# A change to a kernel

A Trainium2 kernel in Tile for eight cores. Each change is traced through the code before it is run; then its result is given, and at the end why.

## The inputs

From the reference program:

~~~python
kernel_name = 'mk_conv_seq_d2_conv_nhwc64_677f05'
~~~

The reference program's inputs, by name, type and shape, before any split over the cores:

~~~text
x: bfloat16 [4, 256, 256, 64]
L0_conv_g1: bfloat16 [64]
L0_conv_b1: bfloat16 [64]
L0_conv_g2: bfloat16 [64]
L0_conv_b2: bfloat16 [64]
L0_conv_w_te: bfloat16 [64, 128]
L0_conv_b_te: bfloat16 [128]
L0_conv_w_fc: bfloat16 [256, 256]
L0_conv_b_fc: bfloat16 [256]
L0_conv_w_tp: bfloat16 [128, 64]
L0_conv_b_tp: bfloat16 [64]
L0_conv_w_fe: bfloat16 [64, 128]
L0_conv_b_fe: bfloat16 [128]
L0_conv_w_dw: bfloat16 [3, 3, 1, 128]
L0_conv_b_dw: bfloat16 [128]
L0_conv_w_fp: bfloat16 [128, 64]
L0_conv_b_fp: bfloat16 [64]
L1_conv_w_real: bfloat16 [64, 128, 128]
L1_conv_w_imag: bfloat16 [64, 128, 128]
~~~

## The kernel

This version passes the check below.

~~~python
import numpy as np
import ml_dtypes
from concourse import mybir, bass
from concourse.libnrt import PhysicalAddress, get_dma_mask_from_physical, logical_to_physical_core_id
from concourse.kernels.custom_comms.operand import DstId, remote_transfer
BF = mybir.dt.bfloat16
F32 = mybir.dt.float32
ALU = mybir.AluOpType
AF = mybir.ActivationFunctionType
N = 256
TWO_PI = 2.0 * np.pi
def input_shard_spec():
    return {
        "x": (("core_a", "core_b"), None, None, None),
        "L1_conv_w_real": (("core_a", "core_b", "hbm"), None, None),
        "L1_conv_w_imag": (("core_a", "core_b", "hbm"), None, None),
    }
def parity_consts(p):
    n = np.arange(N)
    j = np.arange(64)
    hf = []
    for pp in (1 - p, p):
        ang = TWO_PI * np.outer(n, 2 * j + pp) / N
        m = np.concatenate([np.cos(ang), -np.sin(ang)], axis=1)
        if pp == 0:
            m[:, 0] = 1.0
            m[:, 64] = (-1.0) ** n
        hf.append(m)
    perm = np.concatenate([n[0::2], n[1::2]])
    wrow = (n + 128 * p) % N
    m = n[:128]
    sg = 1 - 2 * p
    ev, od = TWO_PI * np.outer(m, n[0::2]) / N, TWO_PI * np.outer(m, n[1::2]) / N
    ce, se, co, so = np.cos(ev), np.sin(ev), sg * np.cos(od), sg * np.sin(od)
    r1, r2, i1, i2 = (np.zeros((N, 258)) for _ in range(4))
    if p == 0:
        q = np.arange(128)
        a = TWO_PI * np.outer(n, q) / N
        r1[:, :128], i1[:, :128] = np.cos(a), -np.sin(a)
        r2[:, 128:256], i2[:, 128:256] = np.cos(a), -np.sin(a)
        r1[:, 256] = (-1.0) ** n
        r2[:, 257] = (-1.0) ** n
    else:
        a = TWO_PI * np.outer(n, n) / N
        r1[:, :256], r2[:, :256] = np.cos(a), np.sin(a)
        i1[:, :256], i2[:, :256] = -np.sin(a), np.cos(a)
    r1, r2, i1, i2 = (v[wrow] for v in (r1, r2, i1, i2))
    muu, muv, mvu, mvv = (np.zeros((258, N)) for _ in range(4))
    if p == 0:
        for k in range(1, 128):
            muu[k, k] += 0.5
            mvv[k, k] += 0.5
            muu[k, N - k] += 0.5
            mvv[k, N - k] += -0.5
            muv[128 + k, k] += -0.5
            mvu[128 + k, k] += 0.5
            muv[128 + k, N - k] += 0.5
            mvu[128 + k, N - k] += 0.5
        muu[0, 0] = 0.5
        muu[256, 128] = 0.5
        mvu[128, 0] = 0.5
        mvu[257, 128] = 0.5
    else:
        muu[:256] = np.eye(N)
        mvv[:256] = np.eye(N)
    muu, muv, mvu, mvv = (v[:, perm] for v in (muu, muv, mvu, mvv))
    w0 = 128 * p
    win = np.concatenate([(w0 - 1 + np.arange(130)) % N, (w0 + 127 + np.arange(130)) % N])
    a = TWO_PI * np.outer(n, win) / N
    ic, is_ = np.cos(a)[perm] / N, np.sin(a)[perm] / N
    ih = []
    for pp in (p, 1 - p):
        a = TWO_PI * np.outer(2 * j + pp, n) / N
        m = np.concatenate([np.cos(a), -np.sin(a)], axis=0) / N
        if pp == 0:
            m[0] = 1.0 / N
            m[64] = (-1.0) ** n / N
        ih.append(m)
    mask = np.ones((128, 2))
    mask[:, p] = 0.0
    ind = {}
    for name, left, right in (("first", p == 0, False), ("last", False, p == 1), ("mid", False, False)):
        t = np.zeros((73, N))
        for dy in range(3):
            for dx in range(3):
                row = t[dy * 3 + dx]
                if dy == 0:
                    row[0] = 1
                if dy == 2:
                    row[N - 1] = 1
                if (dx == 0 and left) or (dx == 2 and right):
                    row[:] = 1
        t[64:73] = t[:9]
        ind[name] = t
    delta = np.zeros((1, 258))
    dlt = np.zeros((1, 128))
    if p == 0:
        delta[0, 0] = 1.0
        dlt[0, 0] = float(N * N)
    return dict(hfo=hf[0], hf=hf[1], ce=ce, se=se, co=co, so=so, r1=r1, r2=r2, i1=i1, i2=i2, muu=muu, muv=muv, mvu=mvu, mvv=mvv, ic=ic, is_=is_, ih0=ih[0],
                ih1=ih[1], mask=mask, ind_first=ind["first"], ind_last=ind["last"],
                ind_mid=np.tile(ind["mid"][:, [0, N - 1]], (1, 2)), delta=delta, dlt=dlt)
def common_consts():
    n = np.arange(N)
    c = {"ident": np.eye(128)}
    cc = np.eye(64) - 1.0 / 64
    c["cc2"] = np.concatenate([cc, cc], axis=1)
    ma = np.zeros((N, N))
    for t in range(N):
        for d in range(-12, 13):
            ma[t, min(max(t + d, 0), N - 1)] += 1.0 / 25
    f = np.exp(-1j * TWO_PI * np.outer(np.arange(128), n) / N) @ (np.eye(N) - ma)
    c["rfa"] = np.concatenate([f.real, f.imag], axis=1)
    c["rfb"] = np.concatenate([-f.imag, f.real], axis=1)
    k = np.arange(128)
    ir = 2 * np.cos(TWO_PI * np.outer(k, n) / N) / N
    ii = -2 * np.sin(TWO_PI * np.outer(k, n) / N) / N
    ir[0], ii[0] = 1.0 / N, 0.0
    c["irr"], c["iri"] = ir, ii
    c["mat"] = ma.T
    return c
class Packed:
    def __init__(self, mats):
        self.at, blocks, off = {}, [], 0
        for name, m in mats.items():
            rows, cols = m.shape
            places = []
            for r in range(0, rows, 128):
                b = np.zeros((128, cols))
                part = m[r:r + 128]
                b[: part.shape[0]] = part
                blocks.append(b)
                places.append((off, part.shape[0]))
                off += cols
            self.at[name] = (places, cols)
        self.cols = off
        self.data = np.concatenate(blocks, axis=1).astype(ml_dtypes.bfloat16)
    def get(self, tile, name, part=0, c0=0, c1=None):
        places, cols = self.at[name]
        off, rows = places[part]
        c1 = cols if c1 is None else c1
        return tile[0:rows, off + c0:off + c1]
NAMES_H = ("hfo", "hf")
NAMES_B = ("ce", "se", "co", "so", "r1", "r2", "i1", "i2", "muu", "muv", "mvu", "mvv", "ic", "is_", "delta", "dlt")
NAMES_C = ("ih0", "ih1", "mask", "ind_first", "ind_last", "ind_mid")
def arm_route(arm, r):
    lg = arm.logical - arm.logical % 8 + r
    phys = logical_to_physical_core_id(lg, arm.node_id_4 & 1, trn_type="TRN2")
    return PhysicalAddress.from_phys(phys), get_dma_mask_from_physical(arm.pa.phys, phys)
def arrivals_at_0(arm):
    tot = 0
    for r in range(1, 8):
        lg = arm.logical - arm.logical % 8 + r
        phys = logical_to_physical_core_id(lg, arm.node_id_4 & 1, trn_type="TRN2")
        tot += bin(get_dma_mask_from_physical(phys, arm.pa.phys)).count("1")
    return tot
def halves(mask):
    es = [e for e in range(16) if mask >> e & 1]
    h = len(es) // 2
    return sum(1 << e for e in es[:h]), sum(1 << e for e in es[h:])
KB = 1024
def kernel(tc, ins, outs):
    nc = tc.nc
    out = outs[0]
    x = ins["x"]
    W = {k.replace("L0_conv_", ""): v for k, v in ins.items()}
    POOL = mybir.EngineType.Pool
    V, A, G, T, S = nc.vector, nc.scalar, nc.gpsimd, nc.tensor, nc.sync
    pcs = [parity_consts(p) for p in range(2)]
    pb = [Packed({k: pc[k] for k in NAMES_B}) for pc in pcs]
    ph = [Packed({k: pc[k] for k in NAMES_H}) for pc in pcs]
    pcc = [Packed({k: pc[k] for k in NAMES_C}) for pc in pcs]
    cm = common_consts()
    pm = Packed({k: cm[k] for k in ("ident", "cc2")})
    pa = Packed({k: cm[k] for k in ("rfa", "rfb", "irr", "iri", "mat")})
    d_b = nc.inline_tensor(np.stack([q.data for q in pb]), name="par_b")
    d_c = nc.inline_tensor(np.stack([q.data for q in pcc]), name="par_c")
    d_h = nc.inline_tensor(np.stack([q.data for q in ph]), name="par_h")
    d_m = nc.inline_tensor(pm.data, name="com_m")
    d_a = nc.inline_tensor(pa.data, name="com_a")
    PB, PC, PH = pb[0], pcc[0], ph[0]
    a_all = nc.dram_tensor("a_all", [8, 128, 4096], BF)
    par = S.partition_id() % 2
    with (
        tc.sbuf_pool(name="cst", bufs=1) as cst,
        tc.sbuf_pool(name="big", bufs=1) as big,
    ):
        up = lambda v: v + -v % 32
        O_X, O_UV, O_A = 0, 0, 0
        O_GO, O_GR, O_GS = 48 * KB, 64 * KB, 80 * KB
        O_LN1 = 96 * KB
        O_FZ, O_GT = 96 * KB, 110 * KB
        O_X1 = 122 * KB
        O_AP = O_X1
        O_CB = up(O_X1 + 33280)
        O_RECV = up(O_CB + 2 * PB.cols)
        O_END = up(O_RECV + 4 * 4160)
        O_P = 64 * KB
        O_X2, O_O = 64 * KB, 80 * KB
        O_S = up(O_P + 33280)
        O_NRM = O_S + 2 * 8800
        O_RING = O_CB
        O_TREE = O_END
        O_GD = O_TREE + 6 * KB
        assert O_NRM + 8192 <= O_X1
        fixed = lambda shape, name, off, dt=BF: big.tile(shape, dt, name=name, offset=off)
        ring = [fixed([128, 7, 512], f"ring{q}", O_RING + q * 7 * KB) for q in range(4)]
        recv = [fixed([128, 130, 16], f"recv{q}", O_RECV + q * 4160) for q in range(4)]
        xs = [fixed([128, 128, 64], f"x{h}", O_X + h * 16 * KB) for h in range(2)]
        go = fixed([128, 64, 128], "go", O_GO)
        gr = fixed([128, 64, 128], "gr", O_GR)
        gs = fixed([128, 64, 128], "gs", O_GS)
        cbt = fixed([128, PB.cols], "cbt", O_CB)
        hft = fixed([128, PH.cols], "hft", O_GT + 2 * KB)
        par_a = A.partition_id() % 2
        for half in range(2):
            for h in range(2):
                eng, pr_ = (S, par) if h == 0 else (A, par_a)
                eng.dma_start(out=xs[h][:, half * 64:half * 64 + 64, :],
                              in_=x[0, h * 128:h * 128 + 128, bass.ds(pr_ * 128 + half * 64, 64), :])
        S.dma_start(out=hft[:], in_=d_h[bass.ds(par, 1), :, :].rearrange("o p f -> (o p) f"))
        cmt = cst.tile([128, pm.cols], BF, name="cmt")
        S.dma_start(out=cmt[:], in_=d_m[:, :])
        cct = cst.tile([128, PC.cols], BF, name="cct")
        cat = fixed([128, pa.cols], "cat", O_AP)
        S.dma_start(out=cat[:], in_=d_a[:, :])
        wri = [fixed([128, 8, 128], f"wri{i}", O_AP + 2 * pa.cols + i * 2 * KB) for i in range(2)]
        S.dma_start(out=wri[0][:], in_=ins["L1_conv_w_real"][:, :, :].rearrange("c m k -> m c k"))
        S.dma_start(out=wri[1][:], in_=ins["L1_conv_w_imag"][:, :, :].rearrange("c m k -> m c k"))
        O_Q = O_AP + 2 * pa.cols + 4 * KB
        O_AL = O_Q + 2 * KB
        assert O_AL + 8 * KB <= O_CB, O_AL
        aloc = fixed([128, 2, 8, 256], "aloc", O_AL)
        def col(name, n):
            t = cst.tile([n, 1], BF, name="c_" + name)
            S.dma_start(out=t[:], in_=W[name][:].rearrange("(p o) -> p o", o=1))
            return t
        g1, b1, g2, b2 = (col(k, 64) for k in ("g1", "b1", "g2", "b2"))
        b_te, b_dw = col("b_te", 128), col("b_dw", 128)
        w_te = fixed([64, 128], "w_te", O_AP + 24320)
        S.dma_start(out=w_te[:], in_=W["w_te"][:, :])
        w_fe = fixed([64, 128], "w_fe", O_AP + 24576)
        S.dma_start(out=w_fe[:], in_=W["w_fe"][:, :])
        w_fc = fixed([128, 2, 256], "w_fc", O_AP + 23296)
        S.dma_start(out=w_fc[:], in_=W["w_fc"][:, :].rearrange("(a p) n -> p a n", p=128))
        w_tp = cst.tile([128, 2, 64], BF, name="w_tp")
        S.dma_start(out=w_tp[:, 0, :], in_=W["w_tp"][:, :])
        w_fp = cst.tile([128, 64], BF, name="w_fp")
        S.dma_start(out=w_fp[:], in_=W["w_fp"][:, :])
        b_fc = cst.tile([128, 2], BF, name="b_fc")
        S.dma_start(out=b_fc[:], in_=W["b_fc"][:].rearrange("(a p) -> p a", p=128))
        b_tp = cst.tile([1, 64], BF, name="b_tp")
        S.dma_start(out=b_tp[:], in_=W["b_tp"][:].rearrange("(o c) -> o c", o=1))
        b_fp = cst.tile([128, 64], BF, name="b_fp")
        S.dma_start(out=b_fp[:], in_=W["b_fp"][:].partition_broadcast(128))
        w_dwb = fixed([128, 9, 128], "w_dwb", O_AP + 18944)
        S.dma_start(out=w_dwb[:], in_=W["w_dw"][:, :, :, :].rearrange("a b o c -> (a b o) c").partition_broadcast(128))
        w_dw9 = fixed([128, 128], "w_dw9", O_AP + 21248)
        V.memset(w_dw9[:], 0.0)
        for lo in (0, 64):
            S.dma_start(out=w_dw9[lo:lo + 9, :], in_=W["w_dw"][:, :, :, :].rearrange("a b o c -> (a b o) c"))
        b_fe9 = fixed([128, 128], "b_fe9", O_AP + 21504)
        S.dma_start(out=b_fe9[:], in_=W["b_fe"][:].partition_broadcast(128))
        S.dma_start(out=cbt[:], in_=d_b[bass.ds(par, 1), :, :].rearrange("o p f -> (o p) f"))
        S.dma_start(out=cct[:], in_=d_c[bass.ds(par, 1), :, :].rearrange("o p f -> (o p) f"))
        ident = pm.get(cmt, "ident")
        cc2 = pm.get(cmt, "cc2")
        with tc.collective(replica_groups=[list(range(8))], shared_outs=[a_all[:, :, :]] + [r[:] for r in recv] + [gr[:]],
                           sems=7) as cc:
            def rsum(xv, nn, shp, o1, o2, tagname):
                t1 = fixed([128] + shp + [32], "t1" + tagname, o1)
                V.tensor_tensor(out=t1[:], in0=xv(0, 32), in1=xv(32, 64), op=ALU.add)
                ix = (slice(None),) * (1 + len(shp))
                t2 = fixed([128] + shp + [16], "t2" + tagname, o2)
                V.tensor_tensor(out=t2[:], in0=t1[ix + (slice(0, 16),)], in1=t1[ix + (slice(16, 32),)], op=ALU.add)
                return t2
            def rstd(s1, s2, shp, eps, r2, v):
                V.scalar_tensor_tensor(out=v[:], in0=s1[:], scalar=-1.0 / 64, in1=s1[:], op0=ALU.mult, op1=ALU.mult)
                V.tensor_tensor(out=v[:], in0=v[:], in1=s2[:], op=ALU.add)
                V.tensor_scalar(out=v[:], in0=v[:], scalar1=1.0 / 64, scalar2=eps, op0=ALU.mult, op1=ALU.add)
                A.activation(out=v[:], in_=v[:], func=AF.Sqrt)
                V.reciprocal(out=v[:], in_=v[:])
                ix = (slice(None),) * (1 + len(shp))
                V.tensor_copy(out=r2[:], in_=v[ix + (None,)].to_broadcast([128] + shp + [2]))
            EPS = 1e-3
            for half in range(2):
                for h in range(2):
                    nm = f"_{half}{h}"
                    xt = xs[h]
                    wsl = slice(half * 64, half * 64 + 64)
                    xv = lambda a, b: xt[:, wsl, a:b]
                    sq = fixed([128, 64, 64], "sq" + nm, O_LN1)
                    A.activation(out=sq[:], in_=xt[:, wsl, :], func=AF.Square)
                    s1 = fixed([128, 64], "s1" + nm, O_GT + 4 * KB + h * 256, F32)
                    s2 = fixed([128, 64], "s2" + nm, O_GT + 4 * KB + 512 + h * 256, F32)
                    ta = rsum(xv, 64, [64], O_LN1 + 8 * KB, O_LN1 + 12 * KB, "a" + nm)
                    V.tensor_reduce(out=s1[:], in_=ta[:], axis=mybir.AxisListType.X, op=ALU.add)
                    tb = rsum(lambda a, b: sq[:, :, a:b], 64, [64], O_GO, O_GO + 4 * KB, "b" + nm)
                    V.tensor_reduce(out=s2[:], in_=tb[:], axis=mybir.AxisListType.X, op=ALU.add)
                    r2 = fixed([128, 64, 2], "r2" + nm, O_GT + 5 * KB + h * 256)
                    rstd(s1, s2, [64], EPS, r2, fixed([128, 64], "v" + nm, O_GT + 5 * KB + 512 + h * 256, F32))
                    v4 = xt[:, wsl, :].rearrange("p w (a b) -> p w a b", b=2)
                    last = V.tensor_tensor(out=v4, in0=v4, in1=r2[:, :, None, :].to_broadcast([128, 64, 32, 2]), op=ALU.mult)
            with tc.psum_pool(name="ps_a", bufs=1, reuse_waits="tile") as ps:
                for c in range(8):
                    pq = ps.tile([128, 512], F32, name=f"pq{c}", tag="pq", bufs=2)
                    T.matmul(pq[:], lhsT=wri[0][:, c, :], rhs=pa.get(cat, "rfa"), start=True, stop=False)
                    T.matmul(pq[:], lhsT=wri[1][:, c, :], rhs=pa.get(cat, "rfb"), start=False, stop=True)
                    q = fixed([128, 2, 256], f"q{c}", O_Q + (c % 2) * KB)
                    A.copy(out=q[:].rearrange("p a b -> p (a b)"), in_=pq[:])
                    pf = ps.tile([128, 2, 256], F32, name=f"pf{c}", tag="pq", bufs=2)
                    for tt in range(2):
                        T.matmul(pf[:, tt, :], lhsT=ident, rhs=pa.get(cat, "mat", tt), start=True, stop=False)
                        T.matmul(pf[:, tt, :], lhsT=q[:, 0, tt * 128:tt * 128 + 128], rhs=pa.get(cat, "irr"), start=False, stop=False)
                        T.matmul(pf[:, tt, :], lhsT=q[:, 1, tt * 128:tt * 128 + 128], rhs=pa.get(cat, "iri"), start=False, stop=True)
                    A.copy(out=aloc[:, :, c, :], in_=pf[:])
                for side, (nm, dst) in enumerate((("hfo", gs), ("hf", go))):
                    for c4 in range(16):
                        pt = ps.tile([128, 4, 2, 64], F32, name=f"ph{side}{c4}", tag="ph", bufs=4)
                        for ci in range(4):
                            c = c4 * 4 + ci
                            for h in range(2):
                                T.matmul(pt[:, ci, :, :], lhsT=xs[h][:, :, c], rhs=PH.get(hft, nm, h), start=h == 0, stop=h == 1)
                        for ri in range(2):
                            d = dst[:, :, ri * 64 + c4 * 4:ri * 64 + c4 * 4 + 4].rearrange("p s c -> p c s")
                            if ri:
                                V.tensor_copy(out=d, in_=pt[:, :, ri, :])
                            else:
                                A.copy(out=d, in_=pt[:, :, ri, :])
                    if side == 0:
                        for hh in range(2):
                            ss = slice(hh * 32, hh * 32 + 32)
                            for arm in tc.SwitchCoreId([POOL], n=256):
                                pa_, mask = arm_route(arm, (arm.logical % 8) ^ 1)
                                assert mask == 0xFFFF
                                cc.remote_dma_fused([remote_transfer(
                                    dst_ids=[DstId(rid=pa_.rid, pnc=pa_.pnc)], dma_engine_mask=mask, remote_sem=cc.sems[5 + hh].sem,
                                    src=gs[:, ss].rearrange("p s f -> p (s f)"), dst=gr[:, ss].rearrange("p s f -> p (s f)"))])
            inc = cc.remote_dma_broadcast_einops(a_all[:, :, :], aloc[:].rearrange("p a c t -> p (a c t)"), remote_sem=cc.sems[0],
                                                 repeat="R p f -> S R p f")
            for hh in range(2):
                cc.wait_inc(cc.sems[5 + hh], 16, acquire=[gr[:, hh * 32:hh * 32 + 32]])
            cc.wait_inc(cc.sems[0], inc, acquire=[a_all[:, :, :]])
            with tc.issue_after(last.ins):
                with tc.psum_pool(name="ps_w", bufs=1) as ps:
                    gte = fixed([64, 128], "gte", O_AP + 24832)
                    V.tensor_scalar(out=gte[:], in0=w_te[:], scalar1=g1[:, 0:1], scalar2=None, op0=ALU.mult)
                    gfe = fixed([64, 128], "gfe", O_AP + 25088)
                    V.tensor_scalar(out=gfe[:], in0=w_fe[:], scalar1=g2[:, 0:1], scalar2=None, op0=ALU.mult)
                    p0 = ps.tile([128, 512], F32, name="pw0")
                    T.matmul(p0[:, 0:64], lhsT=gte[:], rhs=cc2[:, 0:64], start=True, stop=True)
                    et = fixed([128, 64], "et", O_AP + 25344)
                    V.tensor_copy(out=et[:], in_=p0[:, 0:64])
                    p1 = ps.tile([128, 512], F32, name="pw1")
                    T.matmul(p1[0:64, 0:256], lhsT=et[:], rhs=w_fc[:, 0, :], start=True, stop=True)
                    T.matmul(p1[64:128, 0:256], lhsT=et[:], rhs=w_fc[:, 1, :], start=True, stop=True)
                    wpm = cst.tile([128, 2, 256], BF, name="wpm")
                    V.tensor_copy(out=wpm[:, 0, :], in_=p1[:, 0:256])
                    V.tensor_copy(out=wpm[0:64, 1, :], in_=p1[0:64, 0:256])
                    V.tensor_scalar(out=wpm[64:128, 1, :], in0=p1[64:128, 0:256], scalar1=-1.0, scalar2=None, op0=ALU.mult)
                    p2 = ps.tile([128, 512], F32, name="pw2")
                    T.matmul(p2[:, 0:1], lhsT=w_te[:], rhs=b1[:], start=True, stop=True)
                    bte = cst.tile([128, 1], BF, name="bte")
                    V.tensor_tensor(out=bte[:], in0=p2[:, 0:1], in1=b_te[:], op=ALU.add)
                    p3 = ps.tile([128, 512], F32, name="pw3")
                    T.matmul(p3[0:1, 0:256], lhsT=bte[:], rhs=w_fc[:, 0, :], start=True, stop=True)
                    bdc = cst.tile([1, 256], BF, name="bdc")
                    V.tensor_scalar(out=bdc[:], in0=p3[0:1, 0:256], scalar1=float(N * N), scalar2=None, op0=ALU.mult)
                    bfc = cst.tile([128, 2], F32, name="bfc")
                    V.tensor_copy(out=bfc[:], in_=b_fc[:])
                    V.tensor_scalar(out=w_tp[:, 1, :], in0=w_tp[:, 0, :], scalar1=-1.0, scalar2=None, op0=ALU.mult)
                    p4 = ps.tile([128, 512], F32, name="pw4")
                    T.matmul(p4[:, 0:128], lhsT=cc2[0:64, :], rhs=gfe[:], start=True, stop=True)
                    e2 = fixed([128, 128], "e2", O_AP + 21760, F32)
                    V.tensor_copy(out=e2[:], in_=p4[:, 0:128])
                    wc = cst.tile([128, 3, 3, 128], BF, name="wc")
                    for kind, (lo, hi) in enumerate(((0, 1), (1, 2), (2, 0))):
                        for dy in range(3):
                            V.tensor_tensor(out=wc[0:64, kind, dy, :], in0=e2[0:64, :], in1=w_dwb[0:64, dy * 3 + lo, :], op=ALU.mult)
                            V.tensor_tensor(out=wc[64:128, kind, dy, :], in0=e2[64:128, :], in1=w_dwb[64:128, dy * 3 + hi, :], op=ALU.mult)
                    p5 = ps.tile([128, 512], F32, name="pw5")
                    b2x = fixed([64, 128], "b2x", O_AP + 23040)
                    V.tensor_copy(out=b2x[:], in_=b2[:, 0:1].to_broadcast([64, 128]))
                    T.matmul(p5[:, 0:128], lhsT=b2x[:], rhs=w_fe[:], start=True, stop=True)
                    bp9 = fixed([128, 128], "bp9", O_AP + 22272, F32)
                    V.tensor_tensor(out=bp9[:], in0=p5[:, 0:128], in1=b_fe9[:], op=ALU.add)
                    wb9 = fixed([128, 128], "wb9", O_AP + 22784)
                    V.tensor_tensor(out=wb9[:], in0=bp9[:], in1=w_dw9[:], op=ALU.mult)
                    corr = cst.tile([128, 128], BF, name="corr")
                    V.tensor_scalar(out=corr[:], in0=wb9[:], scalar1=-1.0, scalar2=None, op0=ALU.mult)
                    ones = cst.tile([64, 1], BF, name="ones")
                    V.memset(ones[:], 1.0)
                    p6 = ps.tile([128, 512], F32, name="pw6")
                    T.matmul(p6[:, 0:1], lhsT=wb9[0:64, :], rhs=ones[:], start=True, stop=True)
                    dbias = cst.tile([128, 1], F32, name="dbias")
                    V.tensor_tensor(out=dbias[:], in0=p6[:, 0:1], in1=b_dw[:], op=ALU.add)
            x1 = fixed([128, 2, 130, 64], "x1", O_X1)
            parx = S.partition_id() % 2
            for tt in range(2):
                rows = slice(tt * 128, tt * 128 + 128)
                S.dma_start(out=x1[:, tt, 0:1, :], in_=x[0, rows, bass.ds(parx * 127, 1), :])
                S.dma_start(out=x1[:, tt, 1:129, :], in_=x[0, rows, bass.ds(parx * 128, 128), :])
                S.dma_start(out=x1[:, tt, 129:130, :], in_=x[0, rows, bass.ds(parx * 127 + 128, 1), :])
            uv = fixed([128, 2, 64, 3, 64], "uv", O_UV)
            uvx = cst.tile([128, 3, 2, 64], BF, name="uvx")
            groups = [[0]] + [list(range(s, min(s + 2, 64))) for s in range(1, 64, 2)]
            gts = {}
            def butterfly(s8):
                g = fixed([128, 2, 8, 192], f"gt{s8}", O_GT + (s8 % 2) * 6 * KB)
                ss = slice(s8 * 8, s8 * 8 + 8)
                for i, op in enumerate((ALU.add, ALU.subtract)):
                    V.tensor_tensor(out=g[:, i, :, 0:128], in0=go[:, ss], in1=gr[:, ss], op=op)
                V.tensor_scalar(out=g[:, :, :, 128:192], in0=g[:, :, :, 0:64], scalar1=-1.0, scalar2=None, op0=ALU.mult)
                gts[s8] = g
            with tc.psum_pool(name="ps_b", bufs=1, reuse_waits="tile") as ps:
                for gi, grp in enumerate(groups):
                    first = grp == [0]
                    npos = 258 if first else 256 * len(grp)
                    pf = ps.tile([128, 512], F32, name=f"pF{gi}", tag="pF", bufs=2)
                    if first:
                        for wt in range(2):
                            st, sp = wt == 0, wt == 1
                            src = (go, gr)[wt]
                            gre, gim = src[:, 0, 0:64], src[:, 0, 64:128]
                            T.matmul(pf[0:64, 0:258], lhsT=gre, rhs=PB.get(cbt, "r1", wt), start=st, stop=False)
                            T.matmul(pf[0:64, 0:258], lhsT=gim, rhs=PB.get(cbt, "r2", wt), start=False, stop=sp)
                        for wt in range(2):
                            st, sp = wt == 0, wt == 1
                            src = (go, gr)[wt]
                            gre, gim = src[:, 0, 0:64], src[:, 0, 64:128]
                            T.matmul(pf[64:128, 0:258], lhsT=gre, rhs=PB.get(cbt, "i1", wt), start=st, stop=False)
                            T.matmul(pf[64:128, 0:258], lhsT=gim, rhs=PB.get(cbt, "i2", wt), start=False, stop=sp)
                    else:
                        for si, s in enumerate(grp):
                            if s // 8 not in gts:
                                butterfly(s // 8)
                            for i, (cn, sn) in enumerate((("ce", "se"), ("co", "so"))):
                                o = pf[:, si * 256 + i * 128:si * 256 + i * 128 + 128]
                                T.matmul(o, lhsT=gts[s // 8][:, i, s % 8, 0:128], rhs=PB.get(cbt, cn), start=True, stop=False)
                                T.matmul(o, lhsT=gts[s // 8][:, i, s % 8, 64:192], rhs=PB.get(cbt, sn), start=False, stop=True)
                    f = fixed([128, 512], f"f{gi}", O_FZ + (gi % 4) * KB)
                    V.tensor_copy(out=f[:, 0:npos], in_=pf[:, 0:npos])
                    zs = []
                    for ri in range(2):
                        z = ps.tile([128, 2, 512], F32, name=f"pz{gi}{ri}", tag="pz", bufs=2)
                        for sg in range(2):
                            T.matmul(z[:, sg, 0:npos], lhsT=wpm[:, sg, ri * 128:ri * 128 + 128], rhs=f[:, 0:npos], start=True, stop=not first)
                            if first:
                                T.matmul(z[:, sg, 0:npos], lhsT=bdc[0:1, ri * 128:ri * 128 + 128], rhs=PB.get(cbt, "delta"), start=False, stop=True)
                        zb = fixed([128, 2, 512], f"z{gi}{ri}", O_FZ + 4 * KB + ((gi * 2 + ri) % 5) * 2 * KB)
                        A.activation(out=zb[:, :, 0:npos], in_=z[:, :, 0:npos], func=AF.Gelu, bias=bfc[:, ri:ri + 1])
                        zs.append(zb)
                    if first:
                        pu = ps.tile([128, 3, 2, 64], F32, name="pu0", tag="pu", bufs=2)
                        for kt in range(3):
                            m = 128 if kt < 2 else 2
                            for ri in range(2):
                                for sg in range(2):
                                    T.matmul(pu[0:m, kt, ri, :], lhsT=zs[ri][:, sg, kt * 128:kt * 128 + m],
                                             rhs=w_tp[:, sg if ri else 0, :], start=sg == 0, stop=sg == 1)
                        V.tensor_copy(out=uvx[:, 0:2], in_=pu[:, 0:2])
                        V.tensor_copy(out=uvx[0:2, 2], in_=pu[0:2, 2])
                        pu2 = ps.tile([128, 2, 2, 64], F32, name="pu1", tag="pu", bufs=2)
                        for kt in range(2):
                            for ri, (mu, mv) in enumerate((("muu", "muv"), ("mvu", "mvv"))):
                                seq = [(mu, qt, 0) for qt in range(3)] + [(mv, qt, 1) for qt in range(3)]
                                extra = kt == 0 and ri == 0
                                for i, (m, qt, which) in enumerate(seq):
                                    kk = 128 if qt < 2 else 2
                                    T.matmul(pu2[:, kt, ri, :], lhsT=PB.get(cbt, m, qt, kt * 128, kt * 128 + 128), rhs=uvx[0:kk, qt, which, :],
                                             start=i == 0, stop=i == 5 and not extra)
                                if extra:
                                    T.matmul(pu2[:, kt, ri, :], lhsT=PB.get(cbt, "dlt"), rhs=b_tp[:], start=False, stop=True)
                        for kt in range(2):
                            V.tensor_copy(out=uv[:, kt, :, 1:3, 0].rearrange("p c r -> p r c"), in_=pu2[:, kt])
                    else:
                        ns = len(grp)
                        pu = ps.tile([128, 2, 2, 2, 64], F32, name=f"pu{gi}", tag="pu", bufs=2)
                        for si in range(ns):
                            for kt in range(2):
                                for ri in range(2):
                                    for sg in range(2):
                                        T.matmul(pu[:, kt, si, ri, :], lhsT=zs[ri][:, sg, si * 256 + kt * 128:si * 256 + kt * 128 + 128],
                                                 rhs=w_tp[:, sg if ri else 0, :], start=sg == 0, stop=sg == 1)
                        for kt in range(2):
                            V.tensor_copy(out=uv[:, kt, :, 1:3, grp[0]:grp[0] + ns].rearrange("p c r s -> p s r c"), in_=pu[:, kt, 0:ns])
            pt_ = [fixed([128, 2, 130, 16], f"pp{q}", O_P + q * 8320) for q in range(4)]
            with tc.psum_pool(name="ps_b2", bufs=1, reuse_waits="tile") as ps:
                for q in range(4):
                    for kt in range(2):
                        V.tensor_scalar(out=uv[:, kt, q * 16:q * 16 + 16, 0, :], in0=uv[:, kt, q * 16:q * 16 + 16, 2, :], scalar1=-1.0,
                                        scalar2=None, op0=ALU.mult)
                    for ci in range(16):
                        c = q * 16 + ci
                        pp = ps.tile([128, 512], F32, name=f"pi{c}", tag="pi", bufs=6)
                        for kt in range(2):
                            T.matmul(pp[:, 0:260], lhsT=uv[:, kt, c, 1:3, :].rearrange("p a b -> p (a b)"), rhs=PB.get(cbt, "ic", kt),
                                     start=kt == 0, stop=False)
                            T.matmul(pp[:, 0:260], lhsT=uv[:, kt, c, 0:2, :].rearrange("p a b -> p (a b)"), rhs=PB.get(cbt, "is_", kt),
                                     start=False, stop=kt == 1)
                        src = pp[:, 0:260].rearrange("p (a b) -> p a b", a=2)
                        if c % 2:
                            V.tensor_copy(out=pt_[q][:, :, :, ci], in_=src)
                        else:
                            A.copy(out=pt_[q][:, :, :, ci], in_=src)
                    for arm in tc.SwitchCoreId([POOL], n=256):
                        pa_, mask = arm_route(arm, (arm.logical % 8) ^ 1)
                        assert mask == 0xFFFF
                        cc.remote_dma_fused([remote_transfer(
                            dst_ids=[DstId(rid=pa_.rid, pnc=pa_.pnc)], dma_engine_mask=mask, remote_sem=cc.sems[1 + q].sem,
                            src=pt_[q][:, 1].rearrange("p a b -> p (a b)"), dst=recv[q][:].rearrange("p a b -> p (a b)"))])
                    cc.wait_inc(cc.sems[1 + q], 16, acquire=[recv[q][:]])
        at = fixed([128, 8, 2, 8, 256], "at", O_A)
        for r in range(8):
            S.dma_start(out=at[:, r].rearrange("p a c t -> p (a c t)"), in_=a_all[r, :, :])
        with tc.psum_pool(name="ps_c", bufs=1, reuse_waits="tile") as ps:
            def spectrum_to_x1(c0, c1):
                nn = (c1 - c0) * 16
                for tt in range(2):
                    for q in range(4):
                        pm_ = ps.tile([128, 512], F32, name=f"px{c0}{tt}{q}", tag="m", bufs=4)
                        T.matmul(pm_[:, 0:nn], lhsT=PC.get(cct, "ih0", 0, tt * 128, tt * 128 + 128),
                                 rhs=pt_[q][:, 0, c0:c1, :].rearrange("p a b -> p (a b)"), start=True, stop=False)
                        T.matmul(pm_[:, 0:nn], lhsT=PC.get(cct, "ih1", 0, tt * 128, tt * 128 + 128),
                                 rhs=recv[q][:, c0:c1, :].rearrange("p a b -> p (a b)"), start=False, stop=True)
                        xv = x1[:, tt, c0:c1, q * 16:q * 16 + 16]
                        V.tensor_tensor(out=xv, in0=pm_[:, 0:nn].rearrange("p (a b) -> p a b", b=16), in1=xv, op=ALU.add)
            subs = [(0, 2), (2, 34), (34, 66), (66, 98), (98, 130)]
            for c0, c1 in subs:
                spectrum_to_x1(c0, c1)
            st_tiles = []
            for k in range(4):
                st = fixed([128, 17, 258], f"st{k}", O_S + (k % 2) * 8800)
                V.memset(st[:, :, 0:1], 0.0)
                V.memset(st[:, :, 257:258], 0.0)
                if k:
                    V.tensor_copy(out=st[:, 0, 1:257], in_=st_tiles[-1][:, 16, 1:257])
                st_tiles.append(st)
                for c0, c1 in (subs[:2] if k == 0 else subs[k + 1:k + 2]):
                    n = c1 - c0
                    nrm = fixed([128, 2, n, 64], f"nrm{c0}", O_NRM)
                    for tt in range(2):
                        A.activation(out=nrm[:, tt], in_=x1[:, tt, c0:c1, :], func=AF.Square)
                    s1 = cst.tile([128, 2, n], F32, name=f"u1_{c0}", tag="u1", bufs=2)
                    s2 = cst.tile([128, 2, n], F32, name=f"u2_{c0}", tag="u2", bufs=2)
                    ta = rsum(lambda a, b: x1[:, :, c0:c1, a:b], 0, [2, n], O_TREE, O_TREE + 4 * KB, f"c{c0}")
                    V.tensor_reduce(out=s1[:], in_=ta[:], axis=mybir.AxisListType.X, op=ALU.add)
                    tb = rsum(lambda a, b: nrm[:, :, :, a:b], 0, [2, n], O_TREE, O_TREE + 4 * KB, f"d{c0}")
                    V.tensor_reduce(out=s2[:], in_=tb[:], axis=mybir.AxisListType.X, op=ALU.add)
                    r2 = cst.tile([128, 2, n, 2], BF, name=f"rr{c0}", tag="rr", bufs=2)
                    rstd(s1, s2, [2, n], EPS, r2, cst.tile([128, 2, n], F32, name=f"v2_{c0}", tag="v2", bufs=2))
                    if c0 == 0:
                        V.tensor_scalar(out=r2[:, :, 0, :], in0=r2[:, :, 0, :], scalar1=PC.get(cct, "mask", 0, 0, 1), scalar2=None, op0=ALU.mult)
                    if c1 == 130:
                        V.tensor_scalar(out=r2[:, :, n - 1, :], in0=r2[:, :, n - 1, :], scalar1=PC.get(cct, "mask", 0, 1, 2), scalar2=None, op0=ALU.mult)
                    for tt in range(2):
                        V.tensor_tensor(out=nrm[:, tt].rearrange("p w (a b) -> p w a b", b=2),
                                        in0=x1[:, tt, c0:c1, :].rearrange("p w (a b) -> p w a b", b=2),
                                        in1=r2[:, tt, :, None, :].to_broadcast([128, n, 32, 2]), op=ALU.mult)
                    base = c0 // 2 - 16 * k
                    for pr in range(0, n // 2, 2):
                        np_ = min(2, n // 2 - pr)
                        pt = ps.tile([128, 2, 256], F32, name=f"pt{c0}{pr}", tag="m", bufs=4)
                        for i in range(np_):
                            for tt in range(2):
                                T.matmul(pt[:, i, tt * 128:tt * 128 + 128],
                                         lhsT=nrm[:, tt, (pr + i) * 2:(pr + i) * 2 + 2, :].rearrange("p a b -> p (a b)"), rhs=ident,
                                         start=True, stop=True)
                        A.copy(out=st[:, base + pr:base + pr + np_, 1:257], in_=pt[:, 0:np_, :])
                x2 = fixed([128, 2, 64, 32], f"x2_{k}", O_X2 + (k % 2) * 8 * KB)
                for g in range(8):
                    s0 = 2 * g
                    pc_ = ps.tile([128, 2, 2, 256], F32, name=f"pc{k}{g}", tag="cv", bufs=2)
                    for dy in range(3):
                        T.matmul(pc_[:, 0], lhsT=wc[:, 0, dy, :], rhs=st[:, s0:s0 + 2, dy:dy + 256], start=dy == 0, stop=False)
                    for dy in range(3):
                        T.matmul(pc_[:, 1], lhsT=wc[:, 1, dy, :], rhs=st[:, s0 + 1:s0 + 3, dy:dy + 256], start=dy == 0, stop=False)
                    for dy in range(3):
                        T.matmul(pc_[:, 0], lhsT=wc[0:64, 2, dy, :], rhs=st[0:64, s0 + 1:s0 + 3, dy:dy + 256], start=False, stop=False)
                        T.matmul(pc_[:, 1], lhsT=wc[64:128, 2, dy, :], rhs=st[64:128, s0:s0 + 2, dy:dy + 256], start=False, stop=False)
                    def tab(nm, xy, width):
                        at0 = PC.at[nm][0][0][0]
                        return cct[64 * xy:64 * xy + 64, at0:at0 + width]
                    for xy in range(2):
                        cr = corr[64 * xy:64 * xy + 64, :]
                        mid = tab("ind_mid", xy, 4).rearrange("p (a b) -> p a b", a=2)
                        edge = lambda ap: ap[:, :, 0:256:255]
                        if (k, g, xy) == (0, 0, 0):
                            T.matmul(pc_[:, 0, 0, :], lhsT=cr, rhs=tab("ind_first", 0, 256), start=False, stop=False)
                            T.matmul(edge(pc_[:, 0, 1:2]), lhsT=cr, rhs=mid[:, 0:1], start=False, stop=True)
                        elif (k, g, xy) == (3, 7, 1):
                            T.matmul(pc_[:, 1, 1, :], lhsT=cr, rhs=tab("ind_last", 1, 256), start=False, stop=False)
                            T.matmul(edge(pc_[:, 1, 0:1]), lhsT=cr, rhs=mid[:, 0:1], start=False, stop=True)
                        else:
                            T.matmul(edge(pc_[:, xy]), lhsT=cr, rhs=mid, start=False, stop=True)
                    gd = fixed([128, 2, 2, 256], f"gd{k}{g}", O_GD + ((k * 8 + g) % 3) * 2 * KB)
                    A.activation(out=gd[:], in_=pc_[:], func=AF.Gelu, bias=dbias[:, 0:1])
                    pf = ps.tile([128, 2, 4, 64], F32, name=f"pp{k}{g}", tag="m", bufs=4)
                    for tt in range(2):
                        for sl in range(2):
                            for xy in range(2):
                                T.matmul(pf[:, tt, sl * 2 + xy, :], lhsT=gd[:, xy, sl, tt * 128:tt * 128 + 128], rhs=w_fp[:], start=True, stop=True)
                    idx = 32 * k + 1 + 4 * g
                    V.tensor_tensor(out=x2[:, :, :, g * 4:g * 4 + 4].rearrange("p t c n -> p t n c"), in0=pf[:], in1=x1[:, :, idx:idx + 4, :], op=ALU.add)
                o = fixed([128, 2, 32, 64], f"o{k}", O_O + (k % 2) * 8 * KB)
                for tp in range(2):
                    for cg in range(4):
                        pl = ps.tile([128, 16, 32], F32, name=f"pl{k}{tp}{cg}", tag="m", bufs=4)
                        for ci in range(16):
                            c = cg * 16 + ci
                            for tt in range(2):
                                T.matmul(pl[:, ci, :], lhsT=at[:, c // 8, tt, c % 8, tp * 128:tp * 128 + 128], rhs=x2[:, tt, c, :], start=tt == 0, stop=tt == 1)
                        V.tensor_tensor(out=o[:, tp, :, cg * 16:cg * 16 + 16].rearrange("p n c -> p c n"), in0=pl[:],
                                        in1=b_fp[:, cg * 16:cg * 16 + 16, None].to_broadcast([128, 16, 32]), op=ALU.add)
                for tp in range(2):
                    S.dma_start(out=out[0, tp * 128:tp * 128 + 128, k * 32:k * 32 + 32, :], in_=o[:, tp])
                for j in range(8):
                    tp, q = j // 4, j % 4
                    buf = ring[j % 4]
                    with tc.collective(replica_groups=[list(range(8))], shared_outs=[buf[:]], sems=1, stream=j % 4, alternate_barrier_sems=True) as cc:
                        for arm in tc.SwitchCoreId([POOL], n=256):
                            me = arm.logical % 8
                            if me:
                                pa_, mask = arm_route(arm, 0)
                                cc.remote_dma_fused([remote_transfer(
                                    dst_ids=[DstId(rid=pa_.rid, pnc=pa_.pnc)], dma_engine_mask=mask, remote_sem=cc.sems[0].sem,
                                    src=o[:, tp, q * 8:q * 8 + 8, :].rearrange("p a b -> p (a b)"),
                                    dst=buf[:, me // 2 if me % 2 else 3 + me // 2, :])])
                            else:
                                cc.wait_entry_barrier(synchronizes=[buf[:]])
                                cc.wait_inc(cc.sems[0], arrivals_at_0(arm), acquire=[buf[:]])
                                n0 = k * 32 + q * 8
                                ov = out[:, tp * 128:tp * 128 + 128, :, :].rearrange("b t n c -> t b n c")
                                G.dma_start(out=ov[:, :, 128 + n0:128 + n0 + 8, :], in_=buf[:, 0:4, :].rearrange("p b (n c) -> p b n c", c=64))
                                G.dma_start(out=ov[:, 1:4, n0:n0 + 8, :], in_=buf[:, 4:7, :].rearrange("p b (n c) -> p b n c", c=64))
~~~

## The check

Each version is built for the chip and then run in the instruction-level simulator with its race detector on. The run must end, and the outputs must be finite and agree with the reference within bounds. A version can fail by a data race, a semaphore race, a deadlock, NaN or inf, wrong values, a read of memory that it has not written, or a refusal by the build. The simulator fills memory that was never written with NaN and refuses most reads of bytes that still belong to an earlier tile. Tile gives a tile its slot at its first write; tiles of one tag take their slots in the order in which the code first writes them, while other ready work may be reordered; a deadlock over slots is found when the kernel is built.

## Change 1, to the kernel above

~~~diff
--- before.py
+++ after.py
@@ -267,9 +267,9 @@
         cc2 = pm.get(cmt, "cc2")
         with tc.collective(replica_groups=[list(range(8))], shared_outs=[a_all[:, :, :]] + [r[:] for r in recv] + [gr[:]],
                            sems=7) as cc:
-            def rsum(xv, nn, shp, o1, o2, tagname):
+            def rsum(xv, nn, shp, o1, o2, tagname, eng=V):
                 t1 = fixed([128] + shp + [32], "t1" + tagname, o1)
-                V.tensor_tensor(out=t1[:], in0=xv(0, 32), in1=xv(32, 64), op=ALU.add)
+                eng.tensor_tensor(out=t1[:], in0=xv(0, 32), in1=xv(32, 64), op=ALU.add)
                 ix = (slice(None),) * (1 + len(shp))
                 t2 = fixed([128] + shp + [16], "t2" + tagname, o2)
                 V.tensor_tensor(out=t2[:], in0=t1[ix + (slice(0, 16),)], in1=t1[ix + (slice(16, 32),)], op=ALU.add)
@@ -289,58 +289,18 @@
                     xt = xs[h]
                     wsl = slice(half * 64, half * 64 + 64)
                     xv = lambda a, b: xt[:, wsl, a:b]
-                    sq = fixed([128, 64, 64], "sq" + nm, O_LN1)
+                    sq = fixed([128, 64, 64], "sq" + nm, O_LN1 if h else O_GS)
                     A.activation(out=sq[:], in_=xt[:, wsl, :], func=AF.Square)
                     s1 = fixed([128, 64], "s1" + nm, O_GT + 4 * KB + h * 256, F32)
                     s2 = fixed([128, 64], "s2" + nm, O_GT + 4 * KB + 512 + h * 256, F32)
-                    ta = rsum(xv, 64, [64], O_LN1 + 8 * KB, O_LN1 + 12 * KB, "a" + nm)
+                    ta = rsum(xv, 64, [64], 32 * KB + h * 4 * KB, 40 * KB + h * 4 * KB, "a" + nm, G)
                     V.tensor_reduce(out=s1[:], in_=ta[:], axis=mybir.AxisListType.X, op=ALU.add)
-                    tb = rsum(lambda a, b: sq[:, :, a:b], 64, [64], O_GO, O_GO + 4 * KB, "b" + nm)
+                    tb = rsum(lambda a, b: sq[:, :, a:b], 64, [64], O_GO + h * 8 * KB, O_GO + h * 8 * KB + 4 * KB, "b" + nm)
                     V.tensor_reduce(out=s2[:], in_=tb[:], axis=mybir.AxisListType.X, op=ALU.add)
                     r2 = fixed([128, 64, 2], "r2" + nm, O_GT + 5 * KB + h * 256)
                     rstd(s1, s2, [64], EPS, r2, fixed([128, 64], "v" + nm, O_GT + 5 * KB + 512 + h * 256, F32))
                     v4 = xt[:, wsl, :].rearrange("p w (a b) -> p w a b", b=2)
                     last = V.tensor_tensor(out=v4, in0=v4, in1=r2[:, :, None, :].to_broadcast([128, 64, 32, 2]), op=ALU.mult)
-            with tc.psum_pool(name="ps_a", bufs=1, reuse_waits="tile") as ps:
-                for c in range(8):
-                    pq = ps.tile([128, 512], F32, name=f"pq{c}", tag="pq", bufs=2)
-                    T.matmul(pq[:], lhsT=wri[0][:, c, :], rhs=pa.get(cat, "rfa"), start=True, stop=False)
-                    T.matmul(pq[:], lhsT=wri[1][:, c, :], rhs=pa.get(cat, "rfb"), start=False, stop=True)
-                    q = fixed([128, 2, 256], f"q{c}", O_Q + (c % 2) * KB)
-                    A.copy(out=q[:].rearrange("p a b -> p (a b)"), in_=pq[:])
-                    pf = ps.tile([128, 2, 256], F32, name=f"pf{c}", tag="pq", bufs=2)
-                    for tt in range(2):
-                        T.matmul(pf[:, tt, :], lhsT=ident, rhs=pa.get(cat, "mat", tt), start=True, stop=False)
-                        T.matmul(pf[:, tt, :], lhsT=q[:, 0, tt * 128:tt * 128 + 128], rhs=pa.get(cat, "irr"), start=False, stop=False)
-                        T.matmul(pf[:, tt, :], lhsT=q[:, 1, tt * 128:tt * 128 + 128], rhs=pa.get(cat, "iri"), start=False, stop=True)
-                    A.copy(out=aloc[:, :, c, :], in_=pf[:])
-                for side, (nm, dst) in enumerate((("hfo", gs), ("hf", go))):
-                    for c4 in range(16):
-                        pt = ps.tile([128, 4, 2, 64], F32, name=f"ph{side}{c4}", tag="ph", bufs=4)
-                        for ci in range(4):
-                            c = c4 * 4 + ci
-                            for h in range(2):
-                                T.matmul(pt[:, ci, :, :], lhsT=xs[h][:, :, c], rhs=PH.get(hft, nm, h), start=h == 0, stop=h == 1)
-                        for ri in range(2):
-                            d = dst[:, :, ri * 64 + c4 * 4:ri * 64 + c4 * 4 + 4].rearrange("p s c -> p c s")
-                            if ri:
-                                V.tensor_copy(out=d, in_=pt[:, :, ri, :])
-                            else:
-                                A.copy(out=d, in_=pt[:, :, ri, :])
-                    if side == 0:
-                        for hh in range(2):
-                            ss = slice(hh * 32, hh * 32 + 32)
-                            for arm in tc.SwitchCoreId([POOL], n=256):
-                                pa_, mask = arm_route(arm, (arm.logical % 8) ^ 1)
-                                assert mask == 0xFFFF
-                                cc.remote_dma_fused([remote_transfer(
-                                    dst_ids=[DstId(rid=pa_.rid, pnc=pa_.pnc)], dma_engine_mask=mask, remote_sem=cc.sems[5 + hh].sem,
-                                    src=gs[:, ss].rearrange("p s f -> p (s f)"), dst=gr[:, ss].rearrange("p s f -> p (s f)"))])
-            inc = cc.remote_dma_broadcast_einops(a_all[:, :, :], aloc[:].rearrange("p a c t -> p (a c t)"), remote_sem=cc.sems[0],
-                                                 repeat="R p f -> S R p f")
-            for hh in range(2):
-                cc.wait_inc(cc.sems[5 + hh], 16, acquire=[gr[:, hh * 32:hh * 32 + 32]])
-            cc.wait_inc(cc.sems[0], inc, acquire=[a_all[:, :, :]])
             with tc.issue_after(last.ins):
                 with tc.psum_pool(name="ps_w", bufs=1) as ps:
                     gte = fixed([64, 128], "gte", O_AP + 24832)
@@ -394,6 +354,46 @@
                     T.matmul(p6[:, 0:1], lhsT=wb9[0:64, :], rhs=ones[:], start=True, stop=True)
                     dbias = cst.tile([128, 1], F32, name="dbias")
                     V.tensor_tensor(out=dbias[:], in0=p6[:, 0:1], in1=b_dw[:], op=ALU.add)
+            with tc.psum_pool(name="ps_a", bufs=1, reuse_waits="tile") as ps:
+                for c in range(8):
+                    pq = ps.tile([128, 512], F32, name=f"pq{c}", tag="pq", bufs=2)
+                    T.matmul(pq[:], lhsT=wri[0][:, c, :], rhs=pa.get(cat, "rfa"), start=True, stop=False)
+                    T.matmul(pq[:], lhsT=wri[1][:, c, :], rhs=pa.get(cat, "rfb"), start=False, stop=True)
+                    q = fixed([128, 2, 256], f"q{c}", O_Q + (c % 2) * KB)
+                    A.copy(out=q[:].rearrange("p a b -> p (a b)"), in_=pq[:])
+                    pf = ps.tile([128, 2, 256], F32, name=f"pf{c}", tag="pq", bufs=2)
+                    for tt in range(2):
+                        T.matmul(pf[:, tt, :], lhsT=ident, rhs=pa.get(cat, "mat", tt), start=True, stop=False)
+                        T.matmul(pf[:, tt, :], lhsT=q[:, 0, tt * 128:tt * 128 + 128], rhs=pa.get(cat, "irr"), start=False, stop=False)
+                        T.matmul(pf[:, tt, :], lhsT=q[:, 1, tt * 128:tt * 128 + 128], rhs=pa.get(cat, "iri"), start=False, stop=True)
+                    A.copy(out=aloc[:, :, c, :], in_=pf[:])
+                for side, (nm, dst) in enumerate((("hfo", gs), ("hf", go))):
+                    for c4 in range(16):
+                        pt = ps.tile([128, 4, 2, 64], F32, name=f"ph{side}{c4}", tag="ph", bufs=4)
+                        for ci in range(4):
+                            c = c4 * 4 + ci
+                            for h in range(2):
+                                T.matmul(pt[:, ci, :, :], lhsT=xs[h][:, :, c], rhs=PH.get(hft, nm, h), start=h == 0, stop=h == 1)
+                        for ri in range(2):
+                            d = dst[:, :, ri * 64 + c4 * 4:ri * 64 + c4 * 4 + 4].rearrange("p s c -> p c s")
+                            if ri:
+                                V.tensor_copy(out=d, in_=pt[:, :, ri, :])
+                            else:
+                                A.copy(out=d, in_=pt[:, :, ri, :])
+                    if side == 0:
+                        for hh in range(2):
+                            ss = slice(hh * 32, hh * 32 + 32)
+                            for arm in tc.SwitchCoreId([POOL], n=256):
+                                pa_, mask = arm_route(arm, (arm.logical % 8) ^ 1)
+                                assert mask == 0xFFFF
+                                cc.remote_dma_fused([remote_transfer(
+                                    dst_ids=[DstId(rid=pa_.rid, pnc=pa_.pnc)], dma_engine_mask=mask, remote_sem=cc.sems[5 + hh].sem,
+                                    src=gs[:, ss].rearrange("p s f -> p (s f)"), dst=gr[:, ss].rearrange("p s f -> p (s f)"))])
+            inc = cc.remote_dma_broadcast_einops(a_all[:, :, :], aloc[:].rearrange("p a c t -> p (a c t)"), remote_sem=cc.sems[0],
+                                                 repeat="R p f -> S R p f")
+            for hh in range(2):
+                cc.wait_inc(cc.sems[5 + hh], 16, acquire=[gr[:, hh * 32:hh * 32 + 32]])
+            cc.wait_inc(cc.sems[0], inc, acquire=[a_all[:, :, :]])
             x1 = fixed([128, 2, 130, 64], "x1", O_X1)
             parx = S.partition_id() % 2
             for tt in range(2):
@@ -403,7 +403,8 @@
                 S.dma_start(out=x1[:, tt, 129:130, :], in_=x[0, rows, bass.ds(parx * 127 + 128, 1), :])
             uv = fixed([128, 2, 64, 3, 64], "uv", O_UV)
             uvx = cst.tile([128, 3, 2, 64], BF, name="uvx")
-            groups = [[0]] + [list(range(s, min(s + 2, 64))) for s in range(1, 64, 2)]
+            groups = [list(range(s, min(s + 2, 64))) for s in range(1, 64, 2)]
+            groups.insert(16, [0])
             gts = {}
             def butterfly(s8):
                 g = fixed([128, 2, 8, 192], f"gt{s8}", O_GT + (s8 % 2) * 6 * KB)
@@ -511,8 +512,11 @@
                             src=pt_[q][:, 1].rearrange("p a b -> p (a b)"), dst=recv[q][:].rearrange("p a b -> p (a b)"))])
                     cc.wait_inc(cc.sems[1 + q], 16, acquire=[recv[q][:]])
         at = fixed([128, 8, 2, 8, 256], "at", O_A)
-        for r in range(8):
-            S.dma_start(out=at[:, r].rearrange("p a c t -> p (a c t)"), in_=a_all[r, :, :])
+        gate = cst.tile([128, 16], BF, name="gate")
+        behind = S.dma_start(out=gate[:], in_=recv[3][:, 0, :])
+        with tc.issue_after(behind.ins):
+            for r in range(8):
+                S.dma_start(out=at[:, r].rearrange("p a c t -> p (a c t)"), in_=a_all[r, :, :])
         with tc.psum_pool(name="ps_c", bufs=1, reuse_waits="tile") as ps:
             def spectrum_to_x1(c0, c1):
                 nn = (c1 - c0) * 16
~~~

### Trace

1. Hunks in order.
 - `rsum` gains `eng=V`; its first add runs on `eng`.
 - LN1: `sq` goes to `O_GS` for h=0 and stays at `O_LN1` for h=1. The `ta` scratch moves to 32 KB + 4h and 40 KB + 4h, with its first add on `G`. The `tb` scratch goes to `O_GO + h*8 KB`.
 - The `ps_a` block, the exchange and its waits move below the `ps_w` block.
 - Position group `[0]` moves from first to index 16.
 - A `gate` tile and a DMA out of `recv[3]` are added. The eight `at` loads are issued after that DMA.

2. Scratch bytes for LN1.
 - `xs` tiles are 128\*64\*2 = 16 KB each, so they hold 0–32 KB.
 - `t1a` is 64\*32\*2 = 4 KB: 32–36 KB for h=0 and 36–40 KB for h=1.
 - `t2a` is 2 KB: 40–42 KB and 44–46 KB. `go` starts at 48 KB, so these are clear of it.
 - `tb` for h=0 takes 48–52 and 52–54 KB; for h=1 it takes 56–60 and 60–62 KB. All lie inside `go`'s 48–64 KB.
 - `sq` is 8 KB: 80–88 KB (inside `gs`) or 96–104 KB.
 
 Does `gs` or `go` hold live data then? Their first writes are the copies `d = dst[...]` in `ps_a`, which come later in code. Tile orders a first write after the release of earlier overlapping tiles.
 
 Can the peer's write land on this scratch? The remote destination is `gr` at 64–80 KB, and no scratch tile touches it.

3. Is the `G` add legal? Inputs `xt[:, wsl, 0:32]` and `32:64` and output `t1` are bf16 in SBUF. The Trainium skill's GPSIMD page bars that engine from PSUM, and lists `tensor_tensor` as running on each core's own 16 partitions.
 
 The next reader, `V.tensor_tensor(out=t2[:], ...)`, is on another engine and Tile gives it a semaphore. The in-place `last = V.tensor_tensor(out=v4, in0=v4 ...)` overwrites what `G` and `A` read. The direct path `ta` → `s1` → `rstd` → `r2` already orders it after the `G` read, and `sq` → `tb` → `s2` after the `A` read.
 
 At half=1, `t1a_10` reuses 32 KB after `V` read `t1a_00`, a tracked release. No consecutive `G` instruction reads another's output, so the warning about unsynchronised Q7 cores has no case here. The positional call `"a" + nm, G` matches the new signature, and later `rsum` calls keep the default.

4. Moved `ps_w`. Does it read anything that `ps_a` or the waits produced? Its inputs are `w_te`, `w_fe`, `w_fc`, `w_dwb`, `w_dw9`, `b_fe9`, `cmt` and the columns. Each is filled by a DMA printed above the collective, and `w_dw9` by memset and DMA. `last` is bound in the LN1 loop before it. No operand comes from `ps_a`.

5. Bytes that are now live together, relative to `O_AP`. `pa.cols` = 512+512+256+256+512 = 2048, so:
 - `cat` 0–4096, `wri` 4096–8192, `q` 8192–10240, `aloc` 10240–18432
 - `w_dwb` 18944–21248, `w_dw9` to 21504, `b_fe9` to 21760, `e2` to 22272
 - `bp9` to 22784, `wb9` to 23040, `b2x` to 23296, `w_fc` to 24320
 - `w_te` to 24576, `w_fe` to 24832, `gte` to 25088, `gfe` to 25344, `et` to 25472
 
 These are disjoint. `x1` covers all of them and is still written after both blocks, so its DMAs follow every reader, including the broadcast of `aloc`.

6. PSUM. `ps_w` takes seven one-bank tiles. `ps_a` takes 2 + 4 = 6 banks and `ps_b` takes 2 + 4 + 2 = 8.
 
 `ps_a` reuses `ps_w` banks with tile waits. `ps_w` needs nothing from `ps_a`, so no cycle forms.
 
 Could a `ps_b` tile meet a bank last used by `ps_w`, with `ps_a` in between? How `reuse_waits="tile"` keeps older releases is not printed. The same chain exists with `ps_b` (8), `ps_b2` (6) and `ps_c` (8). Data also order it partly: `ps_b`'s first matmul needs `gts`, made on `V` from `go`, whose copies need `ps_a`. This stays a small doubt.

7. Pool work order. Each core issues the `gr` transfers and the broadcast before `wait_inc(cc.sems[5 + hh], 16, ...)` and `wait_inc(cc.sems[0], inc, ...)`. The moved block keeps sends ahead of waits, and the `ps_w` work before it depends on local data only. The semaphore counts are unchanged.

8. Groups. The list has 32 groups `[1,2] … [61,62], [63]`; `insert(16, [0])` puts `[0]` after `[31,32]`.
 - gi=0, s=1: `butterfly(0)` writes `gt0` at 110–116 KB. This covers `hft` (112–113 KB) and the statistics up to 116 KB, whose readers come earlier in code.
 - gi=15, s=32: `butterfly(4)` reuses slot 0, last held by `gt2`, whose last read was s=23 in gi=11.
 - gi=16: `[0]` reads `go` and `gr` at s=0 directly. Neither is overwritten, since `pt_` at 64 KB is written only in `ps_b2` and `at` (0–64 KB) only after it.
 - gi=32: `[63]`, ns=1, npos=256.

 `uv` columns 0 to 63 are each written once, before `ps_b2` reads them. Slots `gi % 4` and `(gi*2+ri) % 5` do not depend on which group is first.

9. Tag `pu`, two slots. At gi=16 `pu0` takes the slot of group 14's tile. Then `pu1` needs group 15's, released by that group's `uv` copies, which depend on nothing later. Its operand `uvx` comes from `pu0`, already written. Group 17's tile then waits for `pu0`, read by the `uvx` copies. There is no cycle.
 
 Names: the first group's `"pu0"` and `"pu1"` now repeat those of gi=0 and gi=1. Before the change `"pu1"` was already used twice, by the first group and by gi=1, with different shapes, and that version builds. The tag, not the name, selects the slots.

10. Space for `gate`. `PB.cols` = 512+2064+3072+1040+386 = 7074, so `O_CB` = 158208, `O_RECV` = 172384, `O_END` = 189024. `O_GD` = 195168, plus 6144 gives 201312. `cst` sums to about 10496 plus 32 for `gate`, which makes 211840 against about 212,800. It fits by about 1,000 bytes.

11. Gate DMA. `recv[3][:, 0, :]` is [128, 16], as `gate` is. Is it written? `cc.wait_inc(cc.sems[1 + q], 16, acquire=[recv[q][:]])` at q=3 precedes it, and the peer sends the whole 130\*16 row.
 
 Can holding `S` back close a loop between cores? The peer's q=3 send needs `uv`, `cbt` and `pt_`, none of which come from `at`; the only `S` loads it needs were printed earlier.
 
 `ring[3]` (179712–186880) overlaps `recv[3]` from 184864. The gate read is a tracked access, so the ring claim follows it. `at` (0–64 KB) still waits for `uv` and `go`; the NoSync edge only adds order on `S`.

12. Weighing. Values stay the same up to engine choice, each new scratch range is disjoint or released, and every moved read has its writer above it. The riskiest access is `sq` inside `gs` and `tb` inside `go` ahead of the exchange. It is closed by `A.copy(out=d, ...)` and `V.tensor_copy(out=d, ...)` as the later first writes. The residual doubt is the bank handover of step 6. The forecast is a pass.

Verdict before the run: it passes the check (chance of passing: 88 in 100).

### Result

The version passed the check.

## Why change 1 passed

A near version deadlocked:

~~~text
concourse.bass_interp.DeadlockException: Deadlock detected!
Tile t1a_00_179 (needed by I-180, InstTensorTensor from kernel.py::272) is waiting for a slot of tag 'offset=65536 bytes=4096 bufs=1 align_bytes=32' of pool 'big' (bufs=1); live tiles on the bytes of that tag's free slots: gr_113.
Tile t1a_01_202 (needed by I-203, InstTensorTensor from kernel.py::272) is waiting for a slot of tag 'offset=69632 bytes=4096 bufs=1 align_bytes=32' of pool 'big' (bufs=1); live tiles on the bytes of that tag's free slots: gr_113.
[cut]
~~~

From that version to this one:

~~~diff
--- before.py
+++ after.py
@@ -294,5 +294,5 @@
                     s1 = fixed([128, 64], "s1" + nm, O_GT + 4 * KB + h * 256, F32)
                     s2 = fixed([128, 64], "s2" + nm, O_GT + 4 * KB + 512 + h * 256, F32)
-                    ta = rsum(xv, 64, [64], O_GR + h * 4 * KB, O_GR + 8 * KB + h * 4 * KB, "a" + nm, G)
+                    ta = rsum(xv, 64, [64], 32 * KB + h * 4 * KB, 40 * KB + h * 4 * KB, "a" + nm, G)
                     V.tensor_reduce(out=s1[:], in_=ta[:], axis=mybir.AxisListType.X, op=ALU.add)
                     tb = rsum(lambda a, b: sq[:, :, a:b], 64, [64], O_GO + h * 8 * KB, O_GO + h * 8 * KB + 4 * KB, "b" + nm)
~~~

The place most easily broken is the scratch of the first LayerNorm sum. The line that keeps it right is `ta = rsum(xv, 64, [64], 32 * KB + h * 4 * KB, 40 * KB + h * 4 * KB, "a" + nm, G)`. Its tiles end by 46 KB, between `xs` (0–32 KB) and `go` (from 48 KB).

The near version put the first tile of that scratch, `t1a`, at `O_GR + h * 4 * KB`, that is 65536 and 69632. Those are the two offsets in the message, which names `gr_113` as the live tile there.

The rule is in the message: a tile waits for its slot while another tile is live on those bytes. `gr` is live before any printed line sends into it, likely because `shared_outs=[...] + [gr[:]]` claims it when the collective opens. It can be released only after the `butterfly` and group `[0]` reads. Those need `go`, which needs the normalised `xs`, which need `t1a_00`. That closes the cycle; the printed message is cut before showing it whole.

`sq` in `gs` and `tb` in `go` are safe where `gr` was not. Neither tile is in `shared_outs`, and each is first written in `ps_a`, after LN1. The near version ended in the build, so nothing of it reaches a chip.

The trace in hindsight. The forecast was right. Step 2 decided it: it placed the scratch at 32–46 KB and noted that "no scratch tile touches" `gr`. It asked only whether a peer's write could land there. It did not see that `gr`, likely as a shared output, is already live at LN1, so that LN1 scratch on its bytes would deadlock the build. Step 12 accordingly ranked `gs` and `go` as riskiest rather than the distance from `gr`.

Step 4's list of inputs leaves out `w_tp` and `b_fc`, which are also loaded by DMAs above the collective. Recounted: 2048 and 7074 columns, the `O_AP` layout up to 25472, 211840 of about 212,800 bytes, and 32 position groups before the insertion.

Step 6 rested on the unprinted handling of `reuse_waits="tile"`. The pass settles that doubt for the build and simulator; a chip run was not run.

To carry over. When scratch is moved inside an open collective, check its bytes against every tile in `shared_outs`: such a tile can be live before its first printed write, and scratch that its readers depend on then waits for ever.
